# A change to a kernel

A Trainium2 kernel in raw Bass. Each change is traced through the code before it is run; then its result is given, and at the end why.

## The inputs

From the reference program:

~~~python
kernel_name = 'mk_lm_tower_d2_tok_ids1024_r4_724232'
~~~

The reference program's inputs, by name, type and shape:

~~~text
x: int32 [8, 256]
L0_tok_symbol_table: float32 [250, 256]
L0_tok_level_emb: float32 [4, 256]
L0_tok_prec_emb: float32 [7, 256]
L0_tok_scale_weights: float32 [5]
L0_tok_freq_adjust: float32 [128]
L0_tok_comb_weights: float32 [5]
L0_attn_w: float32 [256]
L0_attn_u: float32 [256]
L0_attn_mix_k: float32 [256]
L0_attn_mix_v: float32 [256]
L0_attn_mix_r: float32 [256]
L0_attn_Wk: float32 [256, 256]
L0_attn_Wv: float32 [256, 256]
L0_attn_Wr: float32 [256, 256]
L0_attn_Wo: float32 [256, 256]
L0_ffn_w1: float32 [1024, 256]
L0_ffn_conv_w: float32 [1024, 1, 3]
L0_ffn_conv_b: float32 [1024]
L0_ffn_w2: float32 [256, 1024]
L1_attn_w_attn: float32 [256, 768]
L1_attn_b_attn: float32 [768]
L1_attn_w_proj: float32 [256, 256]
L1_attn_b_proj: float32 [256]
L1_ffn_clip_x: float32 [1]
L1_ffn_clip_down: float32 [1]
L1_ffn_w_gate: float32 [704, 256]
L1_ffn_w_up: float32 [704, 256]
L1_ffn_w_down: float32 [256, 704]
~~~

## The kernel

This version passes the check below. Parts that the changes do not touch are left out, as marked.

~~~python
from contextlib import ExitStack
import numpy as np
import concourse.bass as bass
from concourse import mybir
F32, BF16, I32 = mybir.dt.float32, mybir.dt.bfloat16, mybir.dt.int32
ALU, ACT, AX = mybir.AluOpType, mybir.ActivationFunctionType, mybir.AxisListType
P = 128
B, S, D = 8, 256, 256
TT = S // P
DC = D // P
V = 250
HID, HC = 1024, 8
# ... lines 13 to 30 left out
        self.eng, self.sem, self.base, self.n, self.total = eng, sem, 0, 0, 0
# ... lines 32 to 52 left out
def tower(nc, d, out):
    ctx = ExitStack()
    with ctx:
        def sb(name, shape, dt=F32):
            return ctx.enter_context(nc.sbuf_tensor(name, shape, dt))
        def sem(name):
            return ctx.enter_context(nc.semaphore(name))
# ... lines 60 to 100 left out
        h3 = sb("h3", [P, B * TT, D])
# ... lines 102 to 109 left out
        early = Arena(h3[:].rearrange("p a b -> p (a b)"))
# ... lines 111 to 200 left out
        clips = sb("clips", [P, 2])
# ... lines 202 to 204 left out
        TB = 512
# ... lines 206 to 209 left out
        outb = room.take([2, 4, D])
        xr = outb[:, 0]
        NTB = B * S // TB
# ... lines 213 to 216 left out
        ld_att = sem("ld_att")
# ... lines 218 to 237 left out
        a_xn = sem("a_xn")
        a_xT = sem("a_xT")
        a_xTs = sem("a_xTs")
        a_xd = sem("a_xd")
        a_mix = sem("a_mix")
        a_mixr = sem("a_mixr")
        a_k = sem("a_k")
        a_v = sem("a_v")
        a_r = sem("a_r")
        a_t = [sem(f"a_t{i}") for i in range(4)]
        a_e = [sem(f"a_e{i}") for i in range(5)]
        a_q = sem("a_q")
        a_n = sem("a_n")
        a_rw = sem("a_rw")
        a_o = sem("a_o")
        f_sum = sem("f_sum")
        f_mean = sem("f_mean")
        f_w = sem("f_w")
        f_var = sem("f_var")
        f_rstd = sem("f_rstd")
        f_xq = sem("f_xq")
        f_xqT = sem("f_xqT")
        f_xqTs = sem("f_xqTs")
        f_dqr = sem("f_dqr")
        f_hid = [sem(f"f_hid{i}") for i in range(4)]
        f_deq = sem("f_deq")
        f_taps = sem("f_taps")
        f_conv = sem("f_conv")
        f_silu = sem("f_silu")
        f_hs = sem("f_hs")
        f_hr = sem("f_hr")
        f_cmax = sem("f_cmax")
        f_cmaxT = sem("f_cmaxT")
        f_s2 = sem("f_s2")
        f_s2r = sem("f_s2r")
        f_hq = sem("f_hq")
        f_o = sem("f_o")
        f_h = sem("f_h")
        g_var = sem("g_var")
        g_rstd = sem("g_rstd")
        g_xn = sem("g_xn")
        g_pre = sem("g_pre")
        g_free = sem("g_free")
        g_sum = sem("g_sum")
        g_xT = sem("g_xT")
        g_xTs = sem("g_xTs")
        g_q = sem("g_q")
        g_k = sem("g_k")
        g_v = sem("g_v")
        g_qs = sem("g_qs")
        g_ks = sem("g_ks")
        g_vs = sem("g_vs")
        g_s = sem("g_s")
        g_z = sem("g_z")
        g_tau = sem("g_tau")
        g_p = sem("g_p")
        g_pT = sem("g_pT")
        g_pTs = sem("g_pTs")
        g_y = sem("g_y")
        g_ys = sem("g_ys")
        g_o = sem("g_o")
        g_h = sem("g_h")
        g_flag = sem("g_flag")
        newton_chain = sem("newton_chain")
        again_chain = sem("again_chain")
        w_q8 = sem("w_q8")
        w_q8T = sem("w_q8T")
        i_col = sem("i_col")
        i_row = sem("i_row")
        i_max = sem("i_max")
        i_all = sem("i_all")
        i_x = sem("i_x")
        i_xT = sem("i_xT")
        i_xTs = sem("i_xTs")
        i_g = sem("i_g")
        i_u = sem("i_u")
        i_sg = sem("i_sg")
        i_gu = sem("i_gu")
        j_g = sem("j_g")
        j_gq = sem("j_gq")
        j_m = sem("j_m")
        j_o = sem("j_o")
        j_out = sem("j_out")
        clip_exp = sem("clip_exp")
        stored = [sem("stored_even"), sem("stored_odd")]
        block = ctx.enter_context(nc.Block())
        LD_SMALL, LD_TOK, LD_MIX, LD_TERN, LD_ATT, LD_LATE = (16 * n for n in (6, 7, 2, 4, 9, 2))
        @block.sync
        def _(sp):
            for dst, src in ((tok8[:], d["x"]), (iota[:], d["iota"]),
                             (small[:, 0:5], d["comb"].partition_broadcast(P)),
                             (small[:, 5:10], d["scale"].partition_broadcast(P)),
                             (freqs[:, 0, :], d["freq"].partition_broadcast(P)),
                             (freqs[:, 1, :], d["math_freq"].partition_broadcast(P))):
                sp.dma_start(dst, src).then_inc(ld_small, 16)
            for dst, src in ((prec[:], d["prec"]), (prec_sel[:], d["prec_sel"]),
                             (sym[:], d["sym"].rearrange("c p n -> p c n")),
                             (lev[:], d["lev"]), (pe, d["pe"]), (ident[:], d["ident"]),
                             (tok_bc, d["x"].rearrange("b s -> (b s)").partition_broadcast(P))):
                sp.dma_start(dst, src).then_inc(ld_tok, 16)
            for dst, src in ((cols[:], d["cols"]), (wkvr[:], d["wkvr"])):
                sp.dma_start(dst, src).then_inc(ld_mix, 16)
            sp.wait_ge(lvl_done, 1)
            for j in range(4):
                sp.dma_start(lv_row[j:j + 1, :], lv8[:, 6, :]).then_inc(lvl_moved, 16)
            for dst, src in ((w1f[:], d["w1"]), (w2f[:], d["w2"]), (mask32, d["mask"]), (conv[:], d["conv"])):
                sp.dma_start(dst, src).then_inc(ld_tern, 16)
            for dst, src in ((wqk[:], d["wqk"]), (wv[:], d["wv"]), (bqk[:], d["bqk"]),
                             (v_bias[:], d["v_bias"].partition_broadcast(P)),
                             (wproj[:], d["wproj"]), (b_proj[:], d["b_proj"].partition_broadcast(P)),
                             (inv_k[:], d["inv_k"]), (wdf[:], d["wd"]),
                             (clips[:], d["clips"].partition_broadcast(P))):
                sp.dma_start(dst, src).then_inc(ld_att, 16)
            sp.wait_ge(f_h, B)
            for k in range(2):
                sp.dma_start(wguf[k], d["wgu"][:, k]).then_inc(ld_late, 16)
            out_v = out.rearrange("b (t p) n -> p (b t) n", p=P)
            for tb in range(NTB):
                sp.wait_ge(j_out, tb + 1)
                sp.dma_start(out_v[:, 4 * tb:4 * tb + 4, :], outb[:, tb % 2]).then_inc(stored[tb % 2], 16)
            for half in stored:
                sp.wait_ge(half, 16 * (NTB // 2))
        @block.gpsimd
        def _(pool):
            pool.memset(neg_half[:], -0.5).then_inc(ones_set, 1)
            pool.wait_ge(ones_set, 1)
            for k in range(1, 5):
                pool.wait_ge(pe_scaled, k + 1)
                if k >= 2:
                    pool.wait_ge(pe_chain, k - 1)
                pool.tensor_tensor(pe[:, 0], pe[:, 0], pe[:, k], ALU.add).then_inc(pe_chain, 1)
            def mixer_rsqrt(b):
                pool.wait_ge(a_var, b + 1)
                pool.tensor_tensor(rstd[:], veps[:], neg_half[:], ALU.pow).then_inc(a_rstd, 1)
            def ternary_rsqrt(b):
                pool.wait_ge(f_var, b + 1)
                pool.tensor_tensor(rstd_f[:], veps_f[:], neg_half[:], ALU.pow).then_inc(f_rstd, 1)
            def mixer_receptance(b):
                pool.wait_ge(a_xd, b + 1)
                pool.tensor_tensor(xm[:, 2], xd[:], cols[:, 4, :].unsqueeze(2).broadcast_to([P, DC, S]), ALU.mult)\
                    .then_inc(pool_chain, 1)
                pool.wait_ge(pool_chain, 2 * b + 1)
                pool.tensor_tensor(xm[:, 2], xm[:, 2], xT[:, :, 0:S], ALU.add).then_inc(a_mixr, 1)
            def mixer_denominator(b):
                pool.wait_ge(a_q, b + 1)
                pool.wait_ge(a_e[2], b + 1)
                pool.tensor_tensor(no[:], e3[:], q_s[:, :, 0:S], ALU.mult).then_inc(pool_chain, 1)
                pool.wait_ge(a_e[3], b + 1)
                pool.wait_ge(pool_chain, 2 * b + 2)
                pool.tensor_tensor(no[:], no[:], e4[:], ALU.add).then_inc(a_n, 1)
            mixer_rsqrt(0)
            mixer_receptance(0)
            mixer_denominator(0)
            ternary_rsqrt(0)
            mixer_rsqrt(1)
            with pool.Fori(0, B - 2) as b:
                mixer_receptance(b + 1)
                mixer_denominator(b + 1)
                ternary_rsqrt(b + 1)
                mixer_rsqrt(b + 2)
            mixer_receptance(B - 1)
            mixer_denominator(B - 1)
            ternary_rsqrt(B - 1)
            def attention(first):
                def rsqrt(n):
                    pool.wait_ge(g_var, n)
                    pool.tensor_tensor(rstd[:], veps[:], neg_half[:], ALU.pow).then_inc(g_rstd, 1)
                def residual(b, i):
                    pool.wait_ge(g_q, i + 1)
                    pool.tensor_tensor(h3[:, bass.ds(b * TT, TT), :], h[:, bass.ds(b * TT, TT), :],
                                       b_proj[:].unsqueeze(1).broadcast_to([P, TT, D]), ALU.add)\
                        .then_inc(g_pre, 1)
                def row_sums(i):
                    pool.wait_ge(g_ys, i * QC + QC)
                    pool.tensor_tensor(ysum, ysum, yT, ALU.add).then_inc(g_sum, 1)
                rsqrt(2 * first + 1)
                rsqrt(2 * first + 2)
                residual(0, first)
                with pool.Fori(0, B - 2) as b:
                    rsqrt(2 * b + (2 * first + 3))
                    residual(b + 1, b + (first + 1))
                    row_sums(b + first)
                    rsqrt(2 * b + (2 * first + 4))
                residual(B - 1, first + B - 1)
                row_sums(first + B - 2)
                rsqrt(2 * first + 2 * B - 1)
                row_sums(first + B - 1)
                rsqrt(2 * first + 2 * B)
            attention(0)
            pool.wait_ge(g_flag, 1)
# ... lines 428 to 434 stand in the diff
        @block.scalar
        def _(act):
            act.wait_ge(sm_in, 1)
            act.activation(small[:, 0:10], small[:, 0:10], ACT.Exp).then_inc(sm_exp, 1)
            act.wait_ge(ld_mix, LD_MIX)
            act.activation(wneg[:], cols[:, 0, :], ACT.Exp).then_inc(wexp, 1)
            act.wait_ge(arg_ready, 1)
            act.activation(rnd, arg, ACT.Sin).then_inc(sin_done, 1)
            act.wait_ge(sm_ready, 1)
            for k in range(5):
                act.activation(pe[:, k], pe[:, k], ACT.Copy, scale=small[:, 5 + k:6 + k]).then_inc(pe_scaled, 1)
            def mixer_transposed(b):
                act.wait_ge(a_xT, b + 1)
                act.activation(xT[:, :, 1:S + 1], bank[1][:].rearrange("p (c s) -> p c s", c=DC),
                               ACT.Copy).then_inc(a_xTs, 1)
            def mixer_exponentials(b):
                for j, e in enumerate((e1, e2, e3, e4)):
                    act.wait_ge(a_t[j], b + 1)
                    act.activation(e[:], e[:], ACT.Exp).then_inc(a_e[j], 1)
                act.wait_ge(a_r, b + 1)
                act.activation(er[:], bank[3][:].rearrange("p (c s) -> p c s", c=DC), ACT.Exp,
                               scale=-1.0).then_inc(a_e[4], 1)
            def ternary_transposed(b):
                act.wait_ge(f_xqT, b + 1)
                act.activation(xqT[:], bank[7][:, 0:S].bitcast(BF16).rearrange("p (c s) -> p c s", c=DC),
                               ACT.Copy).then_inc(f_xqTs, 1)
                act.activation(dq_row[:], bank[7][:, S:2 * S], ACT.Copy).then_inc(f_dqr, 1)
            def silu(b):
                for m in range(HC):
                    if m % 2 == 0:
                        act.wait_ge(f_conv, b * 4 + (m // 2 + 1))
                    ins = act.activation(cv[:, m, :], bank[4 + m // 2][:, (m % 2) * S:(m % 2 + 1) * S], ACT.Silu,
                                         bias=conv[:, m, 3:4])
                ins.then_inc(f_silu, 1)
            def hidden_round(b):
                act.wait_ge(f_hs, b + 1)
                act.activation(cv[:], cv[:], ACT.Identity, bias=iota[:, 4:5]).then_inc(f_hr, 1)
            mixer_transposed(0)
            mixer_exponentials(0)
            for m in range(HC):
                for k in range(3):
                    ins = act.activation(taps[:, m, k, :], ident[:], ACT.Copy, scale=conv[:, m, k:k + 1])
            ins.then_inc(f_taps, 1)
            ternary_transposed(0)
            mixer_transposed(1)
            with act.Fori(0, B - 2) as b:
                mixer_exponentials(b + 1)
                silu(b)
                hidden_round(b)
                ternary_transposed(b + 1)
                mixer_transposed(b + 2)
            mixer_exponentials(B - 1)
# ... lines 487 to 492 stand in the diff
                   .then_inc(g_xTs, 1)
                for first, ready, dst, scale, done in ((0, g_q, qT, ATTN_SCALE, g_qs), (2, g_k, kT_s, 1.0, g_ks)):
                    act.wait_ge(ready, i + 1)
                    for m in range(QC):
                        ins = act.activation(dst[:, m, :], bank[first + m // 2][:, (m % 2) * S:(m % 2 + 1) * S],
                                             ACT.Identity, bias=bqk[:, first // 2, m:m + 1], scale=scale)
                    ins.then_inc(done, 1)
            def scores(i, n):
                act.wait_ge(g_s, i * H + (n + 1))
                act.activation(z[:, n, :], bank[2 + n % 2][:, 0:3 * P], ACT.Copy).then_inc(g_z, 1)
            def weigh(i, n):
                act.wait_ge(g_tau, i * len(GROUPS) + (1 if n < GROUPS[0][1] else 2))
                if n >= 4:
                    act.wait_ge(g_pT, i * H + (n - 3))
                for t, lo, hi in ((0, 0, P), (1, P, 3 * P)):
                    ins = act.activation(weights[:, n % 4, lo:hi], z[:, n, lo:hi], ACT.Relu,
                                         bias=ntau[:, 2 * n + t:2 * n + t + 1])
                ins.then_inc(g_p, 1)
            def transposed(i, n):
                act.wait_ge(g_pT, i * H + (n + 1))
                act.activation(PT[:, n % 4, :], bank[n % 2][:, 0:3 * P], ACT.Copy).then_inc(g_pTs, 1)
            def outputs(i, m):
                if m == 0:
                    act.wait_ge(g_free, i + 1)
                    act.wait_ge(g_sum, i + 1)
                act.wait_ge(g_y, i * QC + (m + 1))
                act.activation(yT[:, m, :], bank[5 + m % 2][:, 0:S], ACT.Copy).then_inc(g_ys, 1)
            def heads(i, j):
                if j is not None:
                    weigh(j, 0)
                    weigh(j, 1)
                for n in range(H):
                    if j is not None:
                        if n + 2 < H:
                            weigh(j, n + 2)
                        transposed(j, n)
                        if n % 4 == 2 and n > 4:
                            outputs(j, n // 4 - 1)
                    if i is not None:
                        scores(i, n)
                if j is not None:
                    outputs(j, QC - 1)
            def attention(first):
                if first == 0:
                    queries_keys(0)
                    silu(B - 1)
                    hidden_round(B - 1)
                else:
                    queries_keys(first)
                heads(first, None)
                with act.Fori(0, B - 1) as b:
                    queries_keys(b + (first + 1))
                    heads(b + (first + 1), b + first)
                heads(None, first + B - 1)
            attention(0)
            act.wait_ge(g_flag, 1)
# ... lines 549 to 555 stand in the diff
                    if m >= 3:
                        act.wait_ge(i_gu, tb * FC + (m - 2))
                    act.activation(sg[:, m % 3, :], bank[GATE_BANKS[m % 3]][:], ACT.Silu, scale=gusx[:, 0, m:m + 1])\
                       .then_inc(i_sg, 1)
            for tb in range(NTB):
                act.wait_ge(j_g, tb + 1)
                if tb >= 2:
                    act.wait_ge(j_o, tb - 1)
                act.activation(gq[:, tb % 2], gated[:, :, tb * TB:(tb + 1) * TB], ACT.Identity,
                               bias=iota[:, 3:4]).then_inc(j_gq, 1)
        @block.tensor
        def _(pe_):
            pe_.wait_ge(ld_tok, LD_TOK)
            for c, n in enumerate((P, V - P)):
                mm = pe_.matmul(bank[0][0:n, c * D:(c + 1) * D], prec_sel[:, c * P:c * P + n], prec[:],
                                start=True, stop=True)
            mm.then_inc(prec_mm, 1)
            pe_.wait_ge(tab_ready, 1)
            def embedding(b):
                pe_.wait_ge(a_onehot, b + 1)
                for t in range(TT):
                    n = 0
                    for c, k in enumerate((P, V - P, 4)):
                        for part in range(3):
                            if c < 2:
                                lhs = onehot[0:k, c, t * P:(t + 1) * P]
                            else:
                                lhs = oh_lv[0:k, bass.ds(b * S + t * P, P)]
                            mm = pe_.matmul(bank[1][:, t * D:(t + 1) * D], lhs, tab[0:k, c, part, :],
                                            start=(n == 0), stop=(n == 8))
                            n += 1
                mm.then_inc(a_emb, 1)
            def mixer_transposes(b):
                pe_.wait_ge(a_xn, b + 1)
                for t in range(TT):
                    for c in range(DC):
                        mm = pe_.transpose(bank[1][:, c * S + t * P:c * S + (t + 1) * P],
                                           xn[:, t, c * P:(c + 1) * P], ident[:])
                mm.then_inc(a_xT, 1)
            def mixer_projections(b):
                pe_.wait_ge(a_mix, b + 1)
                for j, done in ((0, a_k), (1, a_v), (2, a_r)):
                    if j == 2:
                        pe_.wait_ge(a_mixr, b + 1)
                    for m in range(DC):
                        for c in range(DC):
                            mm = pe_.matmul(bank[1 + j][:, m * S:(m + 1) * S],
                                            wkvr[:, j, c, m * P:(m + 1) * P], xm[:, j, c, :],
                                            start=(c == 0), stop=(c == DC - 1))
                    mm.then_inc(done, 1)
            def mixer_output(b):
                pe_.wait_ge(a_rw, b + 1)
                for t in range(TT):
                    for c in range(DC):
                        mm = pe_.matmul(bank[0][:, t * D:(t + 1) * D], rw[:, c, t * P:(t + 1) * P],
                                        wkvr[:, 3, c, :], start=(c == 0), stop=(c == DC - 1))
                mm.then_inc(a_o, 1)
            def ternary_transposes(b):
                pe_.wait_ge(f_xq, b + 1)
                xqT_ps = bank[7][:, 0:S].bitcast(BF16)
                for t in range(TT):
                    for c in range(DC):
                        pe_.transpose(xqT_ps[:, c * S + t * P:c * S + (t + 1) * P],
                                      xq[:, t, c * P:(c + 1) * P], ident16[:])
                for t in range(TT):
                    mm = pe_.transpose(bank[7][:, S + t * P:S + (t + 1) * P],
                                       dq[:, t:t + 1].broadcast_to([P, P]), ident[:])
                mm.then_inc(f_xqT, 1)
            def hidden(b):
                pe_.wait_ge(f_xqTs, b + 1)
                pe_.wait_ge(f_dqr, b + 1)
                for m in range(HC):
                    for c in range(DC):
                        mm = pe_.matmul(bank[4 + m // 2][:, (m % 2) * S:(m % 2 + 1) * S],
                                        w1q[:, c, m * P:(m + 1) * P], xqT[:, c, :],
                                        start=(c == 0), stop=(c == DC - 1))
                    if m % 2:
                        mm.then_inc(f_hid[m // 2], 1)
            def convolution(b):
                for m in range(HC):
# ... lines 636 to 672 left out
            def side_by_side(b, last):
# ... lines 674 to 679 left out
                if not last:
# ... lines 681 to 683 left out
                if not last:
# ... lines 685 to 831 left out
            def gate_up_block(tb, last):
                gate_up(tb, 0)
                for m in range(1, FC):
                    if m == 2 and not last:
# ... lines 836 to 838 left out
            with pe_.Fori(0, NTB - 1) as tb:
                gate_up_block(tb, False)
            gate_up_block(NTB - 1, True)
            turn(2)
            for tb in range(NTB):
# ... lines 844 to 851 left out
        def _(dve):
# ... lines 853 to 1078 left out
            def ternary_residual(b):
                dve.wait_ge(f_o, b + 1)
                for t in range(TT):
                    ht = h[:, bass.ds(b * TT + t, 1), :]
                    last = dve.scalar_tensor_tensor(ht, bank[0][:, t * D:(t + 1) * D], dq_h[:, t:t + 1], ht,
                                                    ALU.mult, ALU.add)
                last.then_inc(f_h, 1)
# ... lines 1086 to 1111 left out
            def side_by_side(b, last):
# ... lines 1113 to 1117 left out
                if not last:
# ... lines 1119 to 1125 left out
                if not last:
# ... lines 1127 to 1129 left out
                if not last:
# ... lines 1131 to 1138 left out
            dve.wait_ge(ld_att, LD_ATT)
# ... lines 1140 to 1210 left out
            def residual_beside(c, b, i, n, k):
                hb = h3[:, bass.ds(b * TT, TT), :]
# ... lines 1213 to 1216 left out
                elif k == 8:
                    dve.memset(wait_scratch[:, 10:11], 0.0).then_inc(g_free, 1)
                    for t in range(TT):
                        c.inc(dve.bn_stats(stats[:, t, :], h3[:, bass.ds(b * TT + t, 1), :]))
# ... lines 1221 to 1225 left out
                elif k == 16:
                    dve.wait_ge(g_rstd, n)
                    for t in range(TT):
                        ins = dve.tensor_scalar(xn4[:, bass.ds(b * TT + t, 1), :],
                                                h3[:, bass.ds(b * TT + t, 1), :], mv[:, t, 0:1],
# ... lines 1231 to 1303 left out
            def residual(c, b, i, n):
                dve.wait_ge(g_pre, i + 1)
                dve.wait_ge(g_o, i + 1)
                hb = h3[:, bass.ds(b * TT, TT), :]
# ... lines 1308 to 1311 left out
                c.inc(norm(c, h3, lambda t: xn4[:, bass.ds(b * TT + t, 1), :], b, n))
# ... lines 1313 to 1315 left out
            def int8_weights():
# ... lines 1317 to 1320 left out
                for scale, inverse in ((gus[:], guinv[:]), (ds[:, 0, :], ds[:, 1, :])):
                    step(dve.tensor_scalar(scale, scale, 1e-30, 1.0 / 127.0, ALU.max, ALU.mult))
                    step(dve.reciprocal(inverse, scale))
# ... lines 1324 to 1386 left out
            dve.tensor_tensor(glob[:, 3:4], glob[:, 0:1], iota[:, 2:3], ALU.mult).then_inc(i_col, 1)
            dve.wait_ge(i_row, 1)
            step(dve.tensor_reduce(glob[0:1, 1:2], bank[7][0:1, 0:P], AX.X, ALU.max))
            dve.tensor_scalar(flag[:], glob[0:1, 1:2], B + SUM_TOL, None, ALU.is_gt).then_inc(g_flag, 1)
            dve.wait_ge(g_flag, 1)
            redo = dve.value_load(flag[0:1, 0:1], min_val=0, max_val=1)
            again = Chain(dve, again_chain)
            with dve.If(redo > 0):
                attention(again, B, True)
            dve.wait_ge(clip_exp, 1)
            dve.wait_ge(g_h, B)
            step(dve.tensor_scalar(clips[:], clips[:], 1.0, None, ALU.add))
            step(dve.reciprocal(clips[:], clips[:]))
            step(dve.tensor_scalar(clips[:], clips[:], 1.0 / 127.0, None, ALU.mult))
            def everywhere(n, src):
                step(dve.tensor_reduce(glob[:, 0:1], src, AX.X, ALU.max))
                dve.tensor_copy(glob[:, 3:4], glob[:, 0:1]).then_inc(i_col, 1)
                dve.wait_ge(i_row, n + 1)
                dve.tensor_reduce(glob[0:1, 1:2], bank[7][0:1, 0:P], AX.X, ALU.max).then_inc(i_max, 1)
                dve.wait_ge(i_all, n)
                step(dve.tensor_copy(glob[:, 2:3], bank[7][:, P:P + 1]))
            everywhere(1, amax4[:, 0:B])
            step(dve.tensor_tensor(glob[:, 4:5], glob[:, 2:3], clips[:, 0:1], ALU.mult))
            step(dve.reciprocal(glob[:, 5:6], glob[:, 4:5]))
            step(dve.tensor_scalar(gusx[:], gus[:], glob[:, 4:5], None, ALU.mult))
            def int8_activations(c, tb):
                c.step(dve.tensor_scalar(xr, xn4[:, bass.ds(tb * 4, 4), :], glob[:, 5:6], 127.0, ALU.mult, ALU.min))
                dve.tensor_scalar(xr, xr, -128.0, MAGIC, ALU.max, ALU.add).then_inc(i_x, 1)
            def keep_transposed(tb):
                dve.wait_ge(i_xT, tb + 1)
                for m in range(DC):
                    ins = dve.tensor_scalar(xq4T[:, m, :], bank[m][:], MAGIC, None, ALU.subtract)
                ins.then_inc(i_xTs, 1)
            def gate(tb):
                for m in range(FC):
                    dve.wait_ge(i_u, tb * FC + (m + 1))
                    dve.wait_ge(i_sg, tb * FC + (m + 1))
                    dve.scalar_tensor_tensor(gated[:, m, bass.ds(tb * TB, TB)], bank[UP_BANKS[m % 3]][:],
                                             gusx[:, 1, m:m + 1], sg[:, m % 3, :], ALU.mult, ALU.mult)\
                       .then_inc(i_gu, 1)
            def gated_maximum(c, tb):
                dve.wait_ge(i_gu, tb * FC + FC)
                c.inc(dve.tensor_reduce(amax4[:, bass.ds(tb, 1)], gated[:, :, bass.ds(tb * TB, TB)], AX.XY,
                                        ALU.max, apply_absolute_value=True))
            int8_activations(c, 0)
            keep_transposed(0)
            int8_activations(c, 1)
            PER_I = 2
            with dve.Fori(0, NTB - 2) as tb:
                c.enter(tb, PER_I, NTB - 2)
                gate(tb)
                keep_transposed(tb + 1)
                gated_maximum(c, tb)
                int8_activations(c, tb + 2)
                c.leave()
            gate(NTB - 2)
            keep_transposed(NTB - 1)
            gated_maximum(c, NTB - 2)
            gate(NTB - 1)
            gated_maximum(c, NTB - 1)
            sync()
            everywhere(2, amax4[:, 0:NTB])
            step(dve.tensor_tensor(glob[:, 6:7], glob[:, 2:3], clips[:, 1:2], ALU.mult))
            step(dve.reciprocal(glob[:, 7:8], glob[:, 6:7]))
            step(dve.tensor_scalar(ds_row[:], ds_row[:], glob[:, 6:7], None, ALU.mult))
            def unload(tb):
                dve.wait_ge(j_o, tb + 1)
                if tb >= 2:
                    dve.wait_ge(stored[tb % 2], 16 * (tb // 2))
                ob = outb[:, tb % 2]
                for k in range(2):
                    ins = dve.tensor_tensor(ob[:, 2 * k:2 * k + 2, :],
                                            bank[2 * tb + k][:].rearrange("p (t n) -> p t n", t=2),
                                            ds_row[:].unsqueeze(1).broadcast_to([P, 2, D]), ALU.mult)
                ins.then_inc(j_m, 1)
            for tb in range(NTB):
                gt = gated[:, :, tb * TB:(tb + 1) * TB]
                step(dve.tensor_scalar(gt, gt, glob[:, 7:8], 127.0, ALU.mult, ALU.min))
                dve.tensor_scalar(gt, gt, -128.0, MAGIC, ALU.max, ALU.add).then_inc(j_g, 1)
                if tb >= 2:
# ... lines 1467 to 1472 stand in the diff
    pos = np.arange(S, dtype=np.float32)
    scales = np.array([1.0, 2.0, 4.0, 8.0, 16.0], np.float32)
    div = np.exp(np.arange(0, D, 2, dtype=np.float32) * np.float32(-np.log(10000.0) / D)).astype(np.float32)
    a = ((pos[None, :, None] / scales[:, None, None]).astype(np.float32) * div).astype(np.float32)
    pe = np.stack([np.sin(a), np.cos(a)], -1).reshape(5, S, D).astype(np.float32)
    half = D // 2
    base = (np.float32(1.0) / np.float32(10000.0) ** (np.arange(half, dtype=np.float32) / np.float32(half)))
    ids = {42: 5, 47: 5, 94: 6, 43: 3, 45: 3, 60: 2, 62: 2, 61: 1, 40: 0, 41: 0, 44: 0, 46: 0}
    sel = np.zeros((7, V), np.float32)
    for tok, i in ids.items():
        sel[i, tok] = 1.0
    iota = np.zeros((P, 8), np.float32)
    iota[:, 0] = np.arange(P)
    iota[:, 1] = np.arange(P) + P
    iota[HD::SLOT, 2] = 1.0
    iota[:, 3] = -MAGIC
    iota[:, 4] = MAGIC
    inv_k = np.zeros((P, 2, 8), np.float32)
    inv_k[:, 0] = 1.0 / (CH * np.arange(1, 9))
    inv_k[:, 1, 1:] = 1.0
    m = np.where(np.arange(P)[None, :] > np.arange(P)[:, None], np.float32(NEG), np.float32(0))
    return {
        "pe": np.ascontiguousarray(pe.reshape(5, TT, P, D).transpose(2, 0, 1, 3)),
        "math_freq": (base * np.float32(1.25)).astype(np.float32),
        "prec_sel": sel, "inv_k": inv_k, "iota": iota, "ident": np.eye(P, dtype=np.float32),
        "mask": m,
    }
def _padded(a, axis, n=SLOT):
    a = np.moveaxis(a, axis, -1)
    out = np.zeros(a.shape[:-1] + (H, n), a.dtype)
    out[..., :HD] = a.reshape(a.shape[:-1] + (H, HD))
    return np.moveaxis(out.reshape(a.shape[:-1] + (H * n,)), -1, axis)
def _layout_late(i):
    w, bias = i["L1_attn_w_attn"], i["L1_attn_b_attn"]
    parts = [_padded(w[:, k * D:(k + 1) * D], 1) for k in range(2)]
    bq, bk = (_padded(bias[k * D:(k + 1) * D], 0) for k in range(2))
    rows = lambda a: np.concatenate([a, np.zeros((FC * P - FF,) + a.shape[1:], a.dtype)], 0)
    down = i["L1_ffn_w_down"]
    return {
        "wqk": np.stack([_chunks(a) for a in parts], 1), "wv": _chunks(np.ascontiguousarray(w[:, 2 * D:])),
        "bqk": np.stack([b.reshape(QC, P).T for b in (bq, bk)], 1),
        "v_bias": bias[2 * D:], "wproj": _chunks(_padded(i["L1_attn_w_proj"], 0)), "b_proj": i["L1_attn_b_proj"],
        "wgu": np.stack([_chunks(rows(i["L1_ffn_" + n])) for n in ("w_gate", "w_up")], 1),
        "wd": _chunks(np.concatenate([down, np.zeros((D, FC * P - FF), down.dtype)], 1)),
        "clips": np.concatenate([i["L1_ffn_clip_x"], i["L1_ffn_clip_down"]]),
    }
def _layout(i):
    sym = np.zeros((2, P, D), np.float32)
    sym.reshape(2 * P, D)[:V] = i["L0_tok_symbol_table"]
    cols = np.stack([i["L0_attn_" + n].reshape(DC, P).T for n in ("w", "u", "mix_k", "mix_v", "mix_r")], 1)
    wkvr = np.stack([_chunks(np.ascontiguousarray(i["L0_attn_" + n].T)) for n in ("Wk", "Wv", "Wr", "Wo")], 1)
    return {
        "x": i["x"], "comb": i["L0_tok_comb_weights"], "scale": i["L0_tok_scale_weights"],
        "freq": i["L0_tok_freq_adjust"], "sym": sym, "lev": i["L0_tok_level_emb"], "prec": i["L0_tok_prec_emb"],
        "cols": cols, "wkvr": wkvr,
        **_layout_late(i),
        "w1": _chunks(np.ascontiguousarray(i["L0_ffn_w1"].T)),
        "w2": _chunks(np.ascontiguousarray(i["L0_ffn_w2"].T)),
        "conv": _chunks(np.concatenate([i["L0_ffn_conv_w"][:, 0, :], i["L0_ffn_conv_b"][:, None]], 1)),
    }
def kernel(**inputs):
    import concourse.bacc as _bacc
    from concourse.bass_utils import run_bass_kernel_spmd as _run
    host = {k: np.asarray(v) for k, v in inputs.items()}
    nc = _bacc.Bacc("TRN2", target_bir_lowering=False, num_devices=1)
    arrays, d = {}, {}
    for name, a in {**_layout(host), **_constants()}.items():
        a = np.ascontiguousarray(a)
        arrays[f"in_{name}"] = a
        d[name] = nc.dram_tensor(f"in_{name}", a.shape, mybir.dt.from_np(a.dtype), kind="ExternalInput").ap()
    out = nc.dram_tensor("out_0", (B, S, D), F32, kind="ExternalOutput").ap()
    tower(nc, d, out)
    r = _run(nc, [arrays], core_ids=[0])
    return r.results[0]["out_0"]
~~~

## The check

Each version is built for the chip and then run in the instruction-level simulator with its race detector on. The run must end, and the outputs must be finite and agree with the reference within bounds. A version can fail by a data race, a semaphore race, a deadlock, NaN or inf, wrong values, a read of memory that it has not written, or a refusal by the build. The simulator fills memory that was never written with NaN and refuses most reads of bytes that still belong to an earlier tile.

## Change 1, to the kernel above

~~~diff
--- before.py
+++ after.py
@@ -428,7 +428,7 @@
             redo = pool.value_load(flag[0:1, 0:1], min_val=0, max_val=1)
             with pool.If(redo > 0):
                 attention(B)
-            for tb in range(NTB):
+            for tb in range(NTB - 1):
                 pool.wait_ge(j_m, tb + 1)
                 pool.tensor_tensor(outb[:, tb % 2], outb[:, tb % 2], h3[:, 4 * tb:4 * tb + 4, :], ALU.add)\
                     .then_inc(j_out, 1)
@@ -487,6 +487,8 @@
             silu(B - 2)
             hidden_round(B - 2)
             ternary_transposed(B - 1)
+            act.wait_ge(ld_att, LD_ATT)
+            act.activation(clips[:], clips[:], ACT.Exp, scale=-1.0).then_inc(clip_exp, 1)
             def queries_keys(i):
                 act.wait_ge(g_xT, i + 1)
                 act.activation(xTg[:], bank[2][:].rearrange("p (c s) -> p c s", c=DC), ACT.Copy)\
@@ -549,7 +551,6 @@
             redo = act.value_load(flag[0:1, 0:1], min_val=0, max_val=1)
             with act.If(redo > 0):
                 attention(B)
-            act.activation(clips[:], clips[:], ACT.Exp, scale=-1.0).then_inc(clip_exp, 1)
             with act.Fori(0, NTB) as tb:
                 for m in range(FC):
                     act.wait_ge(i_g, tb * FC + (m + 1))
@@ -1467,6 +1468,9 @@
                     unload(tb - 2)
             unload(NTB - 2)
             unload(NTB - 1)
+            dve.wait_ge(j_m, NTB)
+            last = outb[:, (NTB - 1) % 2]
+            dve.tensor_tensor(last, last, h3[:, 4 * (NTB - 1):4 * NTB, :], ALU.add).then_inc(j_out, 1)
 def _chunks(a, n=P):
     return np.ascontiguousarray(a.reshape(-1, n, a.shape[-1]).transpose(1, 0, 2))
 def _constants():
~~~

### Trace

1. The hunks, in order.
   - Hunk 1 (gpsimd): the final loop shrinks from `range(NTB)` to `range(NTB - 1)`. It touches `outb`, `h3`, `j_m` and `j_out`.
   - Hunk 2 (scalar): the in-place Exp on `clips` moves up to just after `ternary_transposed(B - 1)`, behind a new wait on `ld_att`. It increments `clip_exp`.
   - Hunk 3 (scalar): the old Exp after the If is removed.
   - Hunk 4 (vector): after `unload(NTB - 1)` come a wait on `j_m` for NTB, an add of `h3` into `outb[:, (NTB - 1) % 2]`, and an increment of `j_out`.

2. Hunk 1, the numbers. `NTB = B * S // TB` = 8*256/512 = 4. The gpsimd loop now runs tb = 0, 1, 2, waits for `j_m` 1, 2, 3, and adds into halves 0, 1, 0. It gives `j_out` three increments and hunk 4 gives the fourth. The sync engine waits `j_out` >= 1, 2, 3, 4, so the total still suffices and no count is short.

3. Hunk 2: is `clips` loaded when Exp reads it? The sync block increments `ld_att` for wqk, wv, bqk, v_bias, wproj, b_proj, inv_k, wdf and clips, which is nine DMAs, and `LD_ATT` is 16*9 = 144. The wait is for the full total, so every transfer has landed; the Trainium skill's DMA page says only the full 16 per transfer means this.

4. Can that wait hang? The nine DMAs are issued after `sp.wait_ge(lvl_done, 1)` and before `sp.wait_ge(f_h, B)`. Nothing in between waits on late work by the scalar engine. The vector block also has `dve.wait_ge(ld_att, LD_ATT)` before its attention. No cycle appears in printed lines.

5. Does anything else touch `clips` between the early Exp and its use? It is its own allocation, `sb("clips", [P, 2])`, rather than part of an arena. The printed vector accesses begin after `dve.wait_ge(clip_exp, 1)`. `clip_exp` gets one increment as before, outside any loop. The Exp has legal SBUF operands, and its removal in hunk 3 leaves no second increment. This move closes.

6. Hunk 4, the operands. `last` is [P, 4, D] in SBUF, and `h3[:, 12:16, :]` is the same shape, so the vector engine may take both. Who wrote `outb[:, 1]`? `unload(3)` did, on the same engine, and its final instruction increments `j_m` to 4. `dve.wait_ge(j_m, NTB)` orders that read after the write. The two instructions inside one unload share a queue; the first writes its half earlier, and the Trainium skill calls ScalarE/VectorE queues strict FIFO. The wait covers the later instruction.

7. Does the new add meet an old user of half 1? gpsimd's tb = 1 add and the store of tb = 1 used it. `unload(3)` waits `stored[1]` >= 16, which only the store of tb = 1 can give. So that half is free. `h3` was completed before `dve.wait_ge(g_h, B)`, so those values are settled.

8. Hunk 4, `j_out`: is the vector increment ordered after gpsimd's third? gpsimd tb = 2 waits `j_m` >= 3, which `unload(2)` gives, and then adds into half 0. The vector engine goes on at once: `unload(3)` waits `j_o` >= 4 and `stored[1]` >= 16, then issues two multiplies, waits `j_m` >= 4, adds, and increments `j_out`. The `j_m` increments are all the vector engine's own. `stored[1]` >= 16 implies `j_out` reached 2, not 3. No wait makes the vector engine see gpsimd's tb = 2.

9. The consequence at the sync engine. After stores 0 and 1, `j_out` is 2. The next wait is `j_out` >= 3 before storing `outb[:, 0]`. Either gpsimd's tb = 2 increment or the vector engine's tb = 3 increment can bring it to 3. If the vector one comes first, the store of tb = 2 reads half 0 while gpsimd is still adding residuals there. Formerly gpsimd alone raised `j_out`, in loop order.

10. How likely is that order? Each add covers 1024 fp32 elements per partition. The Trainium skill's GPSIMD page gives about 2.6 cycles per element for a two-input add, near 2.2 µs, while the vector engine has two 512-element multiplies plus a 1024-element add after `j_m` = 3, of the same order. The lengths are close, so timing does not settle it. The missing order does not depend on timing.

11. Weighing. The `clips` move, the shapes and the totals hold. The fault is the `j_out` wait for 3, which two unordered increments from two engines can meet. A data race on `outb[:, 0]` follows only on schedules where the vector engine wins, whereas the ambiguous wait exists on every schedule. The expected failure is a semaphore race on `j_out`.

Verdict before the run: it fails with a semaphore race (chance of passing: 4 in 100).

### Result

The version failed with a semaphore race.

~~~text
SemaphoreRace: DVE (I-6783) increments semaphore 217:j_out from 3 to 4 and is not ordered after SP (I-93)'s wait for it >= 3, which can be met by Pool (I-305) (incremented it to 3) and also by this update: on hardware the wait may pass after either.
~~~

## Trying a fix

Steps 8 and 9 found this fault: I-6783 is the vector add after `unload(NTB - 1)`, I-305 the gpsimd increment for tb = 2, and I-93 the sync wait for 3. The repair must order the vector increment of `j_out` after all `NTB - 1` = 3 gpsimd increments.

~~~diff
--- before.py
+++ after.py
@@ -1470,4 +1470,5 @@
             unload(NTB - 1)
             dve.wait_ge(j_m, NTB)
+            dve.wait_ge(j_out, NTB - 1)
             last = outb[:, (NTB - 1) % 2]
             dve.tensor_tensor(last, last, h3[:, 4 * (NTB - 1):4 * NTB, :], ALU.add).then_inc(j_out, 1)
~~~

With the new wait, only gpsimd can raise `j_out` to 3, and the vector increment follows the increments that the sync wait counted. The gpsimd tb = 2 add needs only `j_m` >= 3, which `unload(2)` has given, so no cycle arises. The total stays 4 and no space is added. The remaining risk is a race in the moved Exp, hidden by the first message; the printed lines make that unlikely. Chance of passing: 94 in 100.

The patched version passed the check.

The run confirms that the added wait removes the message and that no second fault or deadlock follows in the simulator; the patched version was not run on a chip. It cures the fault. Since the wait stands before the add, the vector add can no longer overlap gpsimd's tb = 2 add. The words "must order the vector increment of `j_out` after all" above are too strong: an order after the sync engine's wait for 3 would also be safe, and so would a separate semaphore for the last block.

## Why change 1 failed

For a wait for at least a count, an increment that the wait did not count is safe when it is ordered after the wait, or after the increments that the wait counted. Here it was ordered after neither.

If Vector came first (not run), SP could store `outb[:, 0]` before or during Pool's `h3` add, so block 2 could leave without its residual. The output on a chip could be wrong, because by the code nothing printed holds that store back.

Before the change Pool alone raised `j_out`, in loop order.

The trace in hindsight. The forecast was right. Step 8 decided it, with `stored[1]` >= 16 proving only that `j_out` reached 2; step 9 named the two updates, as the message does, and the store of half 0 exposed to them, which the message does not mention. Step 10's sizes recount: 4 × 256 = 1024 elements, and 1024 × 2.6 / 1.2 GHz is about 2.2 µs. Step 4 on `lvl_done`, step 7 on `h3`, and step 8's "No wait makes the vector engine see" lean partly on left-out lines, the tensor engine's `j_o` lines among them; the message confirms the last. The patched version keeps the `clips` move and passes, so the doubt about steps 4 and 7 is settled for the simulator.

To carry over. When the last trip of a loop moves to another engine but keeps the same counting semaphore, check each earlier threshold: the new increment must be ordered after the wait it could otherwise satisfy, or after the increments which that wait counts, even when the total is right.
